# A change to a kernel

A Trainium2 kernel in raw Bass. Each change is traced through the code before it is run; then its result is given, and at the end why.

## The inputs

The reference program's inputs, by name, type and shape:

~~~text
L0_attn_a_x: float32 [4, 1024, 128]
L0_attn_a_Wq: float32 [128, 128]
L0_attn_a_bq: float32 [128]
L0_attn_a_Wk: float32 [128, 128]
L0_attn_a_bk: float32 [128]
L0_attn_a_Wv: float32 [128, 128]
L0_attn_a_bv: float32 [128]
L0_attn_a_Wo: float32 [128, 128]
L0_attn_a_bo: float32 [128]
L0_attn_a_layerscale: float32 [128]
L0_attn_b_Wq: float32 [128, 1024]
L0_attn_b_Wk: float32 [128, 1024]
L0_attn_b_Wv: float32 [128, 1024]
L0_attn_b_Wo: float32 [1024, 128]
L0_ffn_ln_g: float32 [128]
L0_ffn_ln_b: float32 [128]
L0_ffn_router_w: float32 [128, 8]
L0_ffn_eg: float32 [8, 128]
L0_ffn_eb: float32 [8, 128]
L0_ffn_W1: float32 [8, 128, 512]
L0_ffn_b1: float32 [8, 512]
L0_ffn_W2: float32 [8, 128, 512]
L0_ffn_b2: float32 [8, 512]
L0_ffn_Wo: float32 [8, 512, 128]
L0_ffn_bo: float32 [8, 128]
~~~

## The kernel

This version passes the check below. Parts that the changes do not touch are left out, as marked.

~~~python
import math
from contextlib import ExitStack
import concourse.bass as bass
from concourse import mybir
F32 = mybir.dt.float32
F32R = mybir.dt.float32r
ALU = mybir.AluOpType
ACT = mybir.ActivationFunctionType
AX = mybir.AxisListType.X
P = 128
D = 128
BATCH = 4
# ... lines 13 to 44 left out
def sigmoid_attention(nc, X, ident, w, folded, zeros, sorter, plan, choices, shared):
    with ExitStack() as ctx:
        sb = lambda name, shape, dt=F32: ctx.enter_context(nc.sbuf_tensor("a_" + name, shape, dt))
        bank = lambda name: ctx.enter_context(nc.psum_tensor("a_" + name, [P, HALF], F32))
# ... lines 49 to 91 left out
        with nc.allow_non_contiguous_dma("small vectors, once"), nc.Block(no_gpsimd_drain=True) as block:
# ... lines 93 to 135 left out
            def _(pe):
# ... lines 137 to 159 left out
                def scores(b, u):
# ... lines 161 to 213 left out
                for b in range(BATCH):
                    pe.wait_ge(evac, 6 * b + 6)
                    scores(b, 0)
                    for u in range(2 * TPB):
                        if u + 1 < 2 * TPB:
                            scores(b, u + 1)
# ... lines 220 to 496 left out
class Zeros:
    DEEP = 3
    def __init__(self, nc, ctx):
        self.tile = ctx.enter_context(nc.sbuf_tensor("zeros", [P, self.DEEP * WITH_ID], F32))
        self.made = ctx.enter_context(nc.semaphore("zeros_made"))
    def pool(self, pool):
        pool.memset(self.tile[:], 0.0).then_inc(self.made, 1)
class Clear:
# ... lines 505 to 509 left out
    def sync(self, sp, part, parts):
        if part == 0:
            sp.wait_ge(self.zeros.made, 1)
# ... lines 513 to 516 left out
class Fold:
    def __init__(self, sb, sem, w, folded):
# ... lines 519 to 524 left out
        self.vec_loaded, self.made, self.scaled, self.bias_ready = (sem("fold_" + n) for n in ("vec_loaded", "made", "scaled", "bias_ready"))
# ... lines 526 to 566 left out
    def tensor(self, pe, e, bank):
# ... lines 568 to 574 left out
        last.then_inc(self.made, 1)
    def vector(self, dve, chain, e, bank):
# ... lines 577 to 581 left out
        dve.wait_ge(self.made, e + 1)
# ... lines 583 to 589 left out
        self.both = sb(name + "_both", [P, rows, 2])
# ... lines 591 to 625 left out
        self.parts, self.both = sized("parts", [P, TPB, 6]), sized("both", [P, TPB, 2])
# ... lines 627 to 658 left out
        self.before, self.ones = sb("before", [P, P]), sb("ones", [P, P])
# ... lines 660 to 673 left out
        earlier = [(layer, u) for layer in range(self.layer + 1) for u in range(len(UNITS)) if (layer, u) <= (self.layer, n)]
# ... lines 675 to 970 left out
        both = a.picked[:, 0:2, 0:T]
# ... lines 972 to 1045 left out
        self.ended, self.steps = (sb("small_" + n, [P, SMALL_BLOCKS, E8])[:] for n in ("ended", "steps"))
        self.consts, self.ready = sem("small_consts"), sem("small_ready")
    def pool(self, pool):
        imprecise = dict(base=0, channel_multiplier=0, allow_small_or_imprecise_dtypes=True)
        pool.iota(self.number, pattern=[[1, SMALL_BLOCKS]], **imprecise).then_inc(self.consts, 1)
        pool.iota(self.origin, pattern=[[2 * MOST, EXPERTS]], **imprecise).then_inc(self.consts, 1)
        pool.memset(self.base[:, EXPERTS:EXPERTS + 1], float(2 * (PLACES - 1))).then_inc(self.consts, 1)
    def vector(self, dve, chain):
        E8, blocks, ends = EXPERTS, self.plan.blocks, self.plan.ends
        link, tt, ts, stt = chain.link, dve.tensor_tensor, dve.tensor_scalar, dve.scalar_tensor_tensor
        full, small = self.full_ends[:, 1:E8 + 1], self.small_ends[:, 1:E8 + 1]
        base = self.base[:, 0:E8]
        dve.memset(self.full_ends[:, 0:1], 0.0)
        dve.memset(self.small_ends[:, 0:1], 0.0)
        dve.tensor_tensor(small, ends[:, 0:E8], ends[:, E8:2 * E8], ALU.add)
        link(ts(full, ends[:, E8:2 * E8], float(FULL_BLOCKS), None, ALU.min))
        link(stt(small, full, -2.0, small, ALU.mult, ALU.add))
        dve.wait_ge(self.consts, self.N_CONSTS)
        link(tt(base, full, self.full_ends[:, 0:E8], ALU.subtract))
        link(stt(base, base, 2.0, self.small_ends[:, 0:E8], ALU.mult, ALU.subtract))
        link(tt(base, base, self.origin, ALU.add))
        link(tt(self.step, self.base[:, 1:E8 + 1], base, ALU.subtract))
        most = [P, SMALL_BLOCKS, E8]
        link(tt(self.ended, small.unsqueeze(1).to_broadcast(most), self.number.unsqueeze(2).to_broadcast(most), ALU.is_le))
        link(dve.tensor_reduce(self.owner, self.ended, AX, ALU.add))
        link(tt(self.steps, self.ended, self.step.unsqueeze(1).to_broadcast(most), ALU.mult))
        link(dve.tensor_reduce(self.at, self.steps, AX, ALU.add))
        link(tt(self.at, self.at, self.number, ALU.add))
        ts(blocks[:, 0, FULL_BLOCKS:BLOCKS], self.owner, float(E8 - 1), None, ALU.min).then_inc(self.ready, 1)
        ts(blocks[:, 1, FULL_BLOCKS:BLOCKS], self.at, self.base[:, 0:1], float(2 * (PLACES - 1)), ALU.add, ALU.min).then_inc(self.ready, 1)
    def known(self, eng):
        eng.wait_ge(self.ready, 2)
class BesideSlots:
    FIRST, EVERY = 37, 32
    END = 4 * BATCH * 16 // 2
    def __init__(self, sorter, clear, misc, score, table):
        self.sorter, self.clear, self.misc, self.table = sorter, clear, misc, table
        self.banks = [[score[i][:, h * HALF:(h + 1) * HALF] for h in range(2)] for i in range(2)]
    def when(self, sl):
        n, t = divmod(sl - self.FIRST, self.EVERY)
        return (n, t) if 0 <= n < WHOLE else (0, -1)
    def pool(self, pool, sl):
        s, (n, t) = self.sorter, self.when(sl)
        if t == 10:
            s.pool_gain(pool, n)
        if t == 11:
            s.pool_shift(pool, n)
        if t == 26:
            s.pool_number(pool, n, 0, self.clear if n == 0 else None)
            s.pool_scatter(pool, n, 0, 0, 4)
        if t == 27:
            s.pool_scatter(pool, n, 0, 4, 8)
        if n + 1 < WHOLE:
            if t == 30:
                s.pool_number(pool, n, 1)
                s.pool_scatter(pool, n, 1, 0, 4)
            if t == 31:
                s.pool_scatter(pool, n, 1, 4, 8)
        else:
            if t == 28:
                s.pool_number(pool, n, 1)
                s.pool_scatter(pool, n, 1, 0, 1)
            if t == 29:
                s.pool_scatter(pool, n, 1, 1, 2)
            if t == 30:
                s.pool_scatter(pool, n, 1, 2, 8)
    def pool_rest(self, pool, turned):
        s = self.sorter
        pool.wait_ge(turned, 8 * (self.END - 2))
        self.table.pool_consts(pool)
        for n in (3, 4):
            s.pool_number_both(pool, n)
        for n in (3, 4):
            s.pool_scatter_both(pool, n)
        s.pool_end(pool)
    def tensor(self, pe, sl, k, misc_free, last_use):
        s, (n, t) = self.sorter, self.when(sl)
        half = (t - 13) // 4
        if t in (13, 17) and k == 2:
            misc_free()
            s.turn(pe, n, half, self.misc)
            last_use[0] = (s.xfT_ready, s.halves(n) + half + 1)
# ... lines 1128 to 1134 stand in the diff
    def tensor_end(self, pe, sl, k, prob_ready):
        s, bank = self.sorter, self.banks[0]
        if sl == self.END + 2 and k == 1:
            pe.wait_ge(prob_ready, 4 * self.END)
            s.turn(pe, 3, 0, bank[0])
        if sl == self.END + 2 and k == 3:
            s.route(pe, 3, 0, bank[0])
    def tensor_rest(self, pe):
        s = self.sorter
        s.count(pe, 3, self.banks[0][1])
        s.turn(pe, 4, 0, self.banks[1][0])
        s.route(pe, 4, 0, self.banks[1][0])
        s.count(pe, 4, self.banks[1][1])
    def scalar_turned(self, act, sl):
        n, t = self.when(sl)
        if t in (13, 17):
            self.sorter.copy_turned(act, n, (t - 13) // 4, self.misc[:])
    def scalar(self, act, sl):
        s, (n, t) = self.sorter, self.when(sl)
        if t == 4:
            s.root(act, n, 0)
        if t in (7, 8):
            s.scalar_rows(act, n, t - 7)
        if t == 16:
            s.root(act, n, 1)
        if t in (22, 23):
            s.scalar_z(act, n, t - 22)
    def scalar_end(self, act, sl, k):
        s = self.sorter
        if sl == self.END and k == 3:
            s.load_root_table(act, 2)
        if sl == self.END + 1 and k == 2:
            s.root(act, 3, 0)
        if sl == self.END + 2 and k == 2:
            s.copy_turned(act, 3, 0, self.banks[0][0])
        if sl == self.END + 2 and k == 3:
            s.root(act, 3, 1)
    def scalar_rest(self, act):
        s = self.sorter
        s.scalar_z(act, 3, 0)
        s.scalar_second_z(act, 3)
        s.root(act, 4, 0)
        s.copy_turned(act, 4, 0, self.banks[1][0])
        s.root(act, 4, 1)
        s.scalar_z(act, 4, 0)
        s.scalar_second_z(act, 4)
        self.table.scalar(act)
    def vector(self, dve, chain, sl, wo_taken):
        s, (n, t) = self.sorter, self.when(sl)
        if t in (0, 1, 2, 3):
            if t == 0:
                dve.wait_ge(wo_taken, self.EVERY * (n + 1))
            s.pair_statistics(dve, chain, n, 0, t)
        if t == 4:
            s.aggregate(dve, chain, n)
            s.variance(dve, chain, n, 0)
        if t == 5:
            s.inverse(dve, chain, n, 0)
        if t == 6:
            s.correct(dve, chain, n)
        if t in (12, 13, 14, 15):
            s.pair_statistics(dve, chain, n, 1, t - 12)
        if t == 14:
            s.take_logits(dve, n, 0, self.misc)
        if t == 16:
            s.aggregate(dve, chain, n)
            s.variance(dve, chain, n, 1)
        if t == 17:
            s.inverse(dve, chain, n, 1)
        if t == 18:
            s.take_logits(dve, n, 1, self.misc)
            s.correct(dve, chain, n)
        if t == 19:
            s.best_of(dve, chain, n)
            s.ranked(dve, chain, n)
        if t == 20:
            s.first_ranked(dve, chain, n)
            s.pick_first(dve, chain, n)
            s.second_best(dve, chain, n)
        if t == 21:
# ... lines 1215 to 1273 left out
def run_experts(nc, ident, w, folded, sorted_rows, plan, shared, sems, run, tag):
    QB = ROWS // P
    DEEP, AHEAD = ExpertSems.DEEP, ExpertSems.LOADS_DEEP
    with ExitStack() as ctx:
        sb = lambda name, shape, dt=F32: ctx.enter_context(nc.sbuf_tensor(tag + name, shape, dt))
        bank = lambda name: ctx.enter_context(nc.psum_tensor(tag + name, [P, HALF], F32))
# ... lines 1280 to 1292 left out
        turn, py = bank("turn"), bank("py")
# ... lines 1294 to 1317 left out
        with nc.Block(no_gpsimd_drain=True) as block:
            @block.sync
            def _(sp):
# ... lines 1321 to 1339 left out
                def step(t, i):
                    nxt = t + 2
                    if nxt == BLOCKS or nxt == BLOCKS + 1:
                        return
                    e, at = expert(nxt), place(nxt)
                    if nxt >= AHEAD:
                        sp.wait_ge(down_done, blocks_before + nxt - AHEAD + 1)
                    load_weights(nxt, e)
                    if nxt >= AHEAD:
                        sp.wait_ge(turned, blocks_before + nxt - AHEAD + 1)
                    if nxt == AHEAD:
                        sp.wait_ge(x1_taken, chunks_before + 2)
                    if nxt > AHEAD:
                        sp.wait_ge(y_ready, blocks_before + nxt - AHEAD)
                    load_rows(nxt, at)
                    if nxt >= AHEAD:
                        sp.wait_ge(y_ready, blocks_before + nxt - AHEAD + 1)
                    load_bias(nxt, e)
# ... lines 1358 to 1550 left out
HEADS = 16
# ... lines 1552 to 1554 left out
PAIRS = BATCH * HEADS // 2
QT = 2
GT = 2 * QT
GPP = TPB // QT
# ... lines 1559 to 1708 left out
def block_softmax_attention(nc, X, ident, w, choices, folded, zeros, sorter, plan, shared):
    hT_dram = nc.dram_tensor("b_hT", [D, BATCH * SEQ], F32, kind="Internal").ap()
    with ExitStack() as ctx:
        sb = lambda name, shape, dt=F32: ctx.enter_context(nc.sbuf_tensor("b_" + name, shape, dt))
        psum = lambda name, cols: ctx.enter_context(nc.psum_tensor("b_" + name, [P, cols], F32))
        sem = lambda name: ctx.enter_context(nc.semaphore("b_" + name))
        hb = [sb(f"hb{i}", [P, SEQ]) for i in range(2)]
        wqkv = [sb(f"wqkv{i}", [P, 3, P]) for i in range(2)]
        QS = [[sb(f"QS{i}{h}", [P, SEQ], F32R) for h in range(2)] for i in range(2)]
        KH = [[sb(f"KH{i}{h}", [P, SEQ], F32R) for h in range(2)] for i in range(2)]
        KL = [[sb(f"KL{i}{h}", [P, SEQ], F32R) for h in range(2)] for i in range(2)]
        V = [sb(f"V{i}", [P, TPB, P]) for i in range(2)]
        parts = {"q": (sb("q_high", [P, SEQ], F32R), sb("q_low", [P, SEQ], F32R)),
                 "k": (sb("k_high", [P, SEQ], F32R), sb("k_low", [P, SEQ], F32R))}
        wo = sb("wo", [P, HEADS // 2, D])
        clear = Clear(sem, zeros, folded.sorted_rows[1])
        prob = [[sb(f"prob{i}{t}", [P, SEQ]) for t in range(GT)] for i in range(4)]
        bmax = [sb(f"bmax{i}", [P, GT, NB]) for i in range(2)]
        bsum = [sb(f"bsum{i}", [P, GT, NB]) for i in range(2)]
        neg_m = [sb(f"neg_m{i}", [P, GT]) for i in range(2)]
        run_max = sb("run_max", [P, GT, NB])
        run_sum = sb("run_sum", [P, GT, NB])
        fall = sb("fall", [P, GT, NB])
        inv_l = sb("inv_l", [P, GT, NB])
        weight = [sb(f"weight{i}", [P, GT, NB]) for i in range(2)]
        first_low = sb("first_low", [P, GT, NB])
        first_least = sb("first_least", [P, GT, NB])
        last_one = sb("last_one", [P, GT, NB])
        pT_first = [[sb(f"pT0{i}{h}", [P, HALF]) for h in range(2)] for i in range(2)]
        pT_rest = [[sb(f"pT{k}{h}", [P, HALF]) for h in range(2)] for k in range(1, GT)]
        def pT(g, k):
            return pT_rest[k - 1] if k else pT_first[g % 2]
        oT = [sb(f"oT{i}", [P, QT * P]) for i in range(2)]
        score = [psum(f"score{i}", SEQ) for i in range(2)]
        turn = [psum(f"turn{i}", HALF) for i in range(2)]
        acc = psum("acc", HALF)
        misc = psum("misc", HALF)
        first_banks = [misc] + [score[i][:, h * HALF:(h + 1) * HALF] for i in range(2) for h in range(2)] + [acc]
        names = ("loaded", "scored", "max_ready", "prob_ready", "sum_ready", "gap_ready", "fall_ready",
                 "weight_ready", "scaled", "turned", "evac", "pv_done", "o_ready", "wo_done", "wo_taken",
                 "qk_made", "high_only", "high_ready", "qk_taken", "v_made", "v_taken")
        s = {n: sem(n) for n in names}
        (loaded, scored, max_ready, prob_ready, sum_ready, gap_ready, fall_ready,
         weight_ready, scaled, turned, evac, pv_done, o_ready, wo_done, wo_taken,
         qk_made, high_only, high_ready, qk_taken, v_made, v_taken) = (s[n] for n in names)
        q_dealt, k_dealt = ([sem(f"{kind}_dealt{h}") for h in range(2)] for kind in "qk")
        def dealt(eng, kind, h, pairs):
            if kind == "q":
                eng.wait_ge(q_dealt[h], 32 * pairs)
            else:
                eng.wait_ge(k_dealt[h], 64 * pairs)
        mine = lambda name, shape, dt=F32: sb("l_" + name, shape, dt)
        rows, slots_of = mine("rows", [P, TPB, WITH_ID])[:], mine("slots", [P, 2, TPB], mybir.dt.uint32)[:]
        HALF_UNIT = TPB // 2
        numbered = lambda t: t[:, 0:HALF_UNIT * WITH_ID].rearrange("p (t d) -> p t d", d=WITH_ID)
        plain = lambda t: t[:, 0:HALF_UNIT * D].rearrange("p (t d) -> p t d", d=D)
        free, free_next = prob[0], prob[1]
        third_slots = free[2][:, 0:2 * HALF_UNIT].bitcast(mybir.dt.uint32).rearrange("p (k t) -> p k t", k=2)
        sorter.begin(mine, 1, folded.sorted_rows[1], [rows] * WHOLE + [numbered(free[0]), rows[:, 0:HALF_UNIT, :]],
                     [None] * WHOLE + [numbered(free_next[2]), numbered(free_next[3])],
                     [None] * WHOLE + [plain(free[1]), plain(free[3])],
                     [slots_of] * WHOLE + [third_slots, slots_of], [SortArrays(mine, "")] * len(UNITS))
        used = [0]
        def from_prob(name, shape):
            size = math.prod(shape[1:])
            tile, at = free_next[used[0] // SEQ], used[0] % SEQ
            if at + size > SEQ:
                used[0] += SEQ - at
                tile, at = free_next[used[0] // SEQ], 0
            used[0] += size
            assert used[0] <= 2 * SEQ
            part = tile[:, at:at + size]
            return part.rearrange("p (a b) -> p a b", b=shape[2]) if len(shape) == 3 else part
        table = BlockTable(from_prob, sem, sorter, plan, choices.gates)
        late = BesideSlots(sorter, clear, misc, score, table)
        front = Front(sb, sem, X, ident, choices, folded, prob, hb[0], turn, hT_dram)
        flat = lambda t: t[:].rearrange("p t n -> p (t n)")
        Wq, Wk, Wv, Wo = (w["L0_attn_b_" + n] for n in ("Wq", "Wk", "Wv", "Wo"))
        def slots(eng, slot):
            for j in range(PAIRS // 2):
                for r in range(8):
                    slot(j, r, True, 8 * j + r >= LAG)
            for r in range(LAG + 1):
# ... lines 1792 to 1805 stand in the diff
                raw = lambda ap: ap.bitcast(F32)
                def places(i):
                    return (i // (HEADS // 2)) * SEQ, (i % (HEADS // 2)) * P
                def load(par, token, column):
                    sp.dma_start(hb[par][:], hT_dram[:, token:token + SEQ]).then_inc(loaded, 16)
                    load_weights(par, column)
                def load_weights(par, column):
                    for a, W in enumerate((Wq, Wk, Wv)):
                        sp.dma_start(wqkv[par][:, a, :], W[:, column:column + P]).then_inc(loaded, 16)
                def deal_part(kind, par, part):
                    source = parts[kind][part]
                    for h in range(2):
                        mine = slice(h * HD, (h + 1) * HD)
                        if kind == "q":
                            half = slice(part * HD, (part + 1) * HD)
                            sp.dma_start(raw(QS[par][h][half, :]), raw(source[mine, :])).then_inc(q_dealt[h], 16)
                        else:
                            dst = (KH, KL)[part]
                            sp.dma_start(raw(dst[par][h][0:HD, :]), raw(source[mine, :])).then_inc(k_dealt[h], 16)
                            sp.dma_start(raw(dst[par][h][HD:P, :]), raw(source[mine, :])).then_inc(k_dealt[h], 16)
                def deal_head(kind, part, h):
                    mine = slice(h * HD, (h + 1) * HD)
                    source = parts[kind][part]
                    if kind == "q":
                        half = slice(part * HD, (part + 1) * HD)
                        sp.dma_start(raw(QS[0][h][half, :]), raw(source[mine, :])).then_inc(q_dealt[h], 16)
                    else:
                        dst = (KH, KL)[part]
                        sp.dma_start(raw(dst[0][h][0:HD, :]), raw(source[mine, :])).then_inc(k_dealt[h], 16)
                        sp.dma_start(raw(dst[0][h][HD:P, :]), raw(source[mine, :])).then_inc(k_dealt[h], 16)
                def deal_first_pair():
                    sp.wait_ge(high_only, 2)
                    deal_head("q", 0, 0)
                    deal_head("q", 0, 1)
                    sp.wait_ge(qk_taken, 2)
                    deal_head("q", 1, 0)
                    sp.wait_ge(high_only, 4)
                    deal_head("k", 0, 0)
                    sp.wait_ge(qk_taken, 4)
                    deal_head("k", 1, 0)
                    deal_head("q", 1, 1)
                    deal_head("k", 0, 1)
                    deal_head("k", 1, 1)
                def deal(i, kind, par):
                    sp.wait_ge(high_only, 4 * i + (2 if kind == "q" else 4))
                    deal_part(kind, par, 0)
                    sp.wait_ge(qk_taken, 4 * i + (2 if kind == "q" else 4))
                    deal_part(kind, par, 1)
                front.sync_halves(sp)
                load_weights(0, 0)
                for n in range(1, BATCH):
                    front.sync(sp, n)
                sp.dma_start(wo[:], Wo.rearrange("(c p) d -> p c d", p=P)).then_inc(loaded, 16)
                sorter.sync(sp)
                deal_first_pair()
                def pair(i):
                    par = (i + 1) % 2
                    if i > 0:
                        sp.wait_ge(v_made, 2 * i)
                    if i == 0:
                        sp.wait_ge(front.stored, 16)
                    if i + 1 == HEADS // 2:
                        sp.wait_ge(front.stored, 16 * BATCH)
                    load(par, *places(i + 1))
                    deal(i + 1, "q", par)
                    deal(i + 1, "k", par)
                for i in range(PAIRS - 1):
                    pair(i)
                    if i < CLEAR_IN:
                        clear.sync(sp, i, CLEAR_IN)
                for kind in "qk":
                    for h in range(2):
                        dealt(sp, kind, h, PAIRS)
                clear.sync_end(sp)
            @block.tensor
            def _(pe):
                last_use = [None]
                def misc_free():
                    if last_use[0]:
                        pe.wait_ge(*last_use[0])
                def qk_proj(i, par, u, bank=misc):
                    kind, h = u // 2, u % 2
                    if bank is misc:
                        misc_free()
                    if u == 0:
                        pe.wait_ge(loaded, 64 * (i + 1))
                    pe.matmul(bank[:], wqkv[par][:, kind, :], hb[par][:, h * HALF:(h + 1) * HALF],
                              start=True, stop=True).then_inc(qk_made, 1)
                    if bank is misc:
                        last_use[0] = (high_ready, 4 * i + u + 1)
                def v_proj(i, par, h, bank=misc):
                    if bank is misc:
                        misc_free()
                    for t in range(4):
                        last = pe.matmul(bank[:, t * P:(t + 1) * P], hb[par][:, (4 * h + t) * P:(4 * h + t + 1) * P],
                                         wqkv[par][:, 2, :], start=True, stop=True)
                    last.then_inc(v_made, 1)
                    if bank is misc:
                        last_use[0] = (v_taken, 2 * i + h + 1)
                def pv(g, r, kp):
                    par = (r // GPP) % 2
                    pe.wait_ge(evac, 8 * g + 2 * kp + 2)
                    if kp == 0:
                        if not (isinstance(g, int) and g == 0):
                            pe.wait_ge(o_ready, g)
                        pe.wait_ge(v_taken, 2 * (g // GPP) + 2)
                    for kk in range(2):
                        for h in range(2):
                            kt = 2 * kp + kk
                            last = pe.matmul(acc[h * HD:(h + 1) * HD, 0:QT * P], V[par][:, kt, h * HD:(h + 1) * HD],
                                             pT(g, kp)[h][:, kk * QT * P:(kk + 1) * QT * P],
                                             start=kt == 0, stop=kt == TPB - 1)
                    last.then_inc(pv_done, 1)
                def slot(j, r, scores, finish):
                    sl, par = 8 * j + r, r // GPP
                    g, gr = sl - LAG, (r - LAG) % 8
                    before = not (isinstance(sl, int) and sl <= LAG)
                    for k in range(GT):
                        if scores:
                            h, q = k // QT, (r % GPP) * QT + k % QT
                            if k % QT == 0 and (k == 0 or r % GPP == 0):
                                dealt(pe, "q", h, 2 * j + par + 1)
                                dealt(pe, "k", h, 2 * j + par + 1)
                            if not (isinstance(sl, int) and sl == 0 and k < 2):
                                pe.wait_ge(prob_ready, 4 * sl + k - 1)
                            for c in range(2):
                                for n, Kx in enumerate((KH, KL)):
                                    last = pe.matmul(score[k % 2][:, c * HALF:(c + 1) * HALF], QS[par][h][:, q * P:(q + 1) * P],
                                                     Kx[par][h][:, c * HALF:(c + 1) * HALF], start=n == 0, stop=n == 1)
                            last.then_inc(scored, 1)
                        if finish:
                            if k == 0:
                                pe.wait_ge(scaled, 4 * g + 4)
                                if g == 0:
                                    pe.wait_ge(front.copied, 2 * BATCH)
                            for h in range(2):
                                if before or k > 0:
                                    pe.wait_ge(evac, 8 * g + 2 * k + h - 1)
                                for kk in range(2):
                                    for q in range(QT):
                                        last = pe.transpose(turn[h][:, (kk * QT + q) * P:(kk * QT + q + 1) * P],
                                                            prob[gr % 4][h * QT + q][:, (2 * k + kk) * P:(2 * k + kk + 1) * P],
                                                            ident[:])
                                last.then_inc(turned, 1)
                        if k == 0 and before:
                            for kp in range(GT):
                                pv(g - 1, (gr - 1) % 8, kp)
                        if k == 1 and before:
                            misc_free()
                            pe.wait_ge(o_ready, g)
                            hp = ((g - 1) // GPP) % (HEADS // 2)
                            for q in range(QT):
                                last = pe.matmul(misc[:, q * D:(q + 1) * D], oT[(gr - 1) % 2][:, q * P:(q + 1) * P],
                                                 wo[:, bass.ds(hp, 1), :].rearrange("p a d -> p (a d)"), start=True, stop=True)
                            last.then_inc(wo_done, 1)
                            last_use[0] = (wo_taken, g)
# ... lines 1962 to 1975 stand in the diff
                pe.wait_ge(front.copied, 2)
                for u in range(1, 4):
                    qk_proj(0, 0, u, first_banks[u])
                for h in range(2):
                    v_proj(0, 0, h, first_banks[4 + h])
                front.tensor(pe, 1)
                pe.wait_ge(v_taken, 2)
                slots(pe, slot)
                late.tensor_rest(pe)
            @block.scalar
            def _(act):
                def high(i, u, bank=misc):
                    kind, h = "qk"[u // 2], u % 2
                    act.wait_ge(qk_made, 4 * i + u + 1)
                    if i:
                        for head in range(2):
                            dealt(act, kind, head, i)
                    high, whole = (t[:, h * HALF:(h + 1) * HALF] for t in parts[kind])
                    factor = HD ** -0.5 if kind == "q" else 1.0
                    act.activation(high, bank[:], ACT.Copy, scale=factor).then_inc(high_only, 1)
                    act.activation(whole.bitcast(F32), bank[:], ACT.Copy, scale=factor).then_inc(high_ready, 1)
                def v_copy(i, par, h, clear, bank=misc):
                    act.wait_ge(v_made, 2 * i + h + 1)
                    if clear:
                        act.wait_ge(pv_done, 16 * (i - 1))
                    act.activation(V[par][:, 4 * h:4 * h + 4, :].rearrange("p t e -> p (t e)"), bank[:], ACT.Copy).then_inc(v_taken, 1)
                def slot(j, r, scores, finish):
                    sl = 8 * j + r
                    g, gr = sl - LAG, (r - LAG) % 8
                    before = not (isinstance(sl, int) and sl <= LAG)
                    for k in range(GT):
                        if k == 1 and before:
                            act.wait_ge(pv_done, 4 * g)
                            act.activation(oT[(gr - 1) % 2][:], acc[:, 0:QT * P], ACT.Copy).then_inc(o_ready, 1)
                        if finish:
                            for h in range(2):
                                act.wait_ge(turned, 8 * g + 2 * k + h + 1)
                                if g >= (1 if k else 2):
                                    act.wait_ge(pv_done, 4 * g + k - 3 if k else 4 * g - 7)
                                act.activation(pT(g, k)[h][:], turn[h][:], ACT.Copy).then_inc(evac, 1)
                        if k == 2:
                            late.scalar_turned(act, sl)
                        late.scalar_end(act, sl, k)
                        made = projected(j, r, k, scores)
                        if made and made[0] == "qk":
                            high(made[1], made[3])
                        if made and made[0] == "v":
                            v_copy(*made[1:], clear=not (isinstance(made[1], int) and made[1] < 2))
                        if scores:
                            act.wait_ge(max_ready, 4 * sl + k + 1)
                            if k == 0 and sl >= 4:
                                act.wait_ge(turned, 8 * (sl - 3))
                            if k == 0 and 1 <= sl < 4:
                                act.wait_ge(front.stored, 16 * (sl + 1))
                            act.activation(prob[r % 4][k][:], score[k % 2][:], ACT.Exp,
                                           bias=neg_m[r % 2][:, k:k + 1]).then_inc(prob_ready, 1)
                        front.scalar_beside(act, sl, k)
                        if k == 0 and not (isinstance(sl, int) and sl == 0) and (scores or r == 0):
                            act.wait_ge(gap_ready, sl)
                            act.activation(flat(fall), flat(run_max), ACT.Exp).then_inc(fall_ready, 1)
                    late.scalar(act, sl)
                front.load_root_table(act)
                front.half_gates(act, 0)
                front.half_gates(act, 1)
                front.root(act, 0)
                front.gates(act, 1)
                front.gates(act, 2)
                front.copies(act, 0)
                front.gates(act, 3)
                front.root(act, 1)
                for u in range(4):
                    high(0, u, first_banks[u])
                for h in range(2):
                    v_copy(0, 0, h, False, first_banks[4 + h])
                front.root(act, 2)
                front.copies(act, 1)
                front.scalar_rows(act, 2)
                front.root(act, 3)
                slots(act, slot)
                late.scalar_rest(act)
            @block.vector
            def _(dve):
# ... lines 2058 to 2062 left out
                def slot(j, r, scores, finish):
# ... lines 2064 to 2067 left out
                    rest = not first and (scores or r == 0)
                    n, nr = sl - 1, (r - 1) % 8
                    for k in range(GT):
                        if scores:
# ... lines 2072 to 2077 left out
                        if scores:
# ... lines 2079 to 2090 left out
                        if k == 1 and before:
                            q = (gr - 1) % GPP
# ... lines 2093 to 2096 left out
                        if k > 1 and scores:
                            block_sums(sl, r, k - 2)
                        if k == 1 and rest:
                            if not (isinstance(sl, int) and sl < 3 and scores):
# ... lines 2101 to 2131 left out
            def _(pool):
                def low(i, u):
                    kind, h = "qk"[u // 2], u % 2
# ... lines 2135 to 2142 left out
                def slot(j, r, scores, finish):
                    sl = 8 * j + r
                    late.pool(pool, sl)
                    if sl > 0:
                        for k in range(GT):
                            made = projected((sl - 1) // 8, (sl - 1) % 8, k, sl <= groups)
                            if made and made[0] == "qk":
                                pool.wait_ge(gap_ready, sl)
                                low(made[1], made[3])
                    front.pool_beside(pool, sl)
                    for k in range(GT):
                        if (scores or r == 0) and not (isinstance(sl, int) and sl == 0):
# ... lines 2155 to 2162 left out
def program(nc, w, out):
    with ExitStack() as ctx:
# ... lines 2165 to 2170 left out
        sorter = Sorter(lambda name, shape, dt=F32: ctx.enter_context(nc.sbuf_tensor("l_" + name, shape, dt)),
                        lambda name: ctx.enter_context(nc.semaphore("l_" + name)), X, ident, w)
# ... lines 2173 to 2208 left out
~~~

## The check

Each version is built for the chip and then run in the instruction-level simulator with its race detector on. The run must end, and the outputs must be finite and agree with the reference within bounds. A version can fail by a data race, a semaphore race, a deadlock, NaN or inf, wrong values, a read of memory that it has not written, or a refusal by the build. The simulator fills memory that was never written with NaN and refuses most reads of bytes that still belong to an earlier tile.

## Change 1, to the kernel above

~~~diff
--- before.py
+++ after.py
@@ -1128,7 +1128,7 @@
         if t in (13, 17) and k == 3:
             s.route(pe, n, half, self.misc)
             last_use[0] = (s.logits_taken, s.halves(n) + half + 1)
-        if t == 21 and k == 2:
+        if t == 21 and k == 3:
             misc_free()
             s.count(pe, n, self.misc)
             last_use[0] = (s.counts_taken, s.number(n) + 1)
@@ -1792,14 +1792,13 @@
                 slot(PAIRS // 2, r, False, r < LAG)
         groups = 4 * PAIRS
         def projected(j, r, k, scores):
-            if k >= 2 and scores:
-                rr, n = r, k - 2
-            else:
+            if k < 2 or not scores:
                 return None
-            i, par = 2 * j + rr // GPP + 1, (rr // GPP + 1) % 2
+            i, par, n = 2 * j + r // GPP + 1, (r // GPP + 1) % 2, k - 2
             if i == PAIRS:
                 return None
-            return {0: ("qk", i, par, n), 1: ("qk", i, par, 2 + n), 2: None, 3: ("v", i, par, n)}[rr % GPP]
+            return {(0, 0): ("qk", i, par, 0), (0, 1): ("qk", i, par, 1), (1, 0): ("qk", i, par, 2), (2, 0): ("qk", i, par, 3),
+                    (3, 0): ("v", i, par, 0), (3, 1): ("v", i, par, 1)}.get((r % GPP, n))
         with nc.Block(no_gpsimd_drain=True) as block:
             @block.sync
             def _(sp):
@@ -1962,14 +1961,11 @@
                         front.tensor_beside(pe, sl, k)
                         late.tensor(pe, sl, k, misc_free, last_use)
                         late.tensor_end(pe, sl, k, prob_ready)
-                        if k >= 2 and scores and 2 * j + par + 1 < PAIRS:
-                            i, nxt = 2 * j + par, (par + 1) % 2
-                            if r % GPP == 0:
-                                qk_proj(i + 1, nxt, k - 2)
-                            if r % GPP == 1:
-                                qk_proj(i + 1, nxt, k)
-                            if r % GPP == 3:
-                                v_proj(i + 1, nxt, k - 2)
+                        made = projected(j, r, k, scores)
+                        if made and made[0] == "qk":
+                            qk_proj(*made[1:])
+                        if made and made[0] == "v":
+                            v_proj(*made[1:])
                 front.tensor(pe, 0)
                 pe.wait_ge(front.copied, 1)
                 qk_proj(0, 0, 0, first_banks[0])
~~~

### Trace

1. The hunks, in order.
 - Hunk 1: `late.tensor` issues `s.count` into `misc` at `t == 21`, `k == 3` instead of `k == 2`. It touches the `misc` bank, `last_use` and `counts_taken`.
 - Hunk 2: `projected` moves projection u=3 (second half of k) from `r % 4 == 1, k == 3` to `r % 4 == 2, k == 2`. ACT (`high`) and Pool (`low`) read this map.
 - Hunk 3: the PE slot takes its projections from `projected`, so `qk_proj(..., 3)` moves likewise. It touches `misc`, `qk_made`, `high_only` and `high_ready`.

2. Do the new map and the old PE code agree elsewhere?
 - GPP is TPB // QT. `pv` uses eight kt steps and `range(TPB)` appears as `stop=kt == TPB - 1` with four kp, so TPB is 8 and GPP is 4.
 - For j=0, r=0 the map gives i=1, par=1, u=0 and 1 at k=2 and 3. r=1 gives u=2 at k=2. r=2 gives u=3 at k=2. r=3 gives v halves 0 and 1. r=4 gives i=2, par=0.
 - The order u=0,1,2,3 stands, so `qk_made` reaches 4i+u+1 in order and `high` waits for the same value.
 - At j=15, r=4..7, i is 32 = PAIRS, and the map returns None as the old guard did.
 - Argument order: `made[1:]` is (i, par, u), matching `qk_proj(i, par, u)` and `v_proj(i, par, h)`. Closed.

3. Does the later u=3 starve the deals?
 - Pool runs `low` in the slot after the projection, so u=3 of r=2 runs in slot r=3 behind `pool.wait_ge(gap_ready, sl)`.
 - The K deals of that pair are needed by PE at r=4, k=0, through `dealt(pe, "k", h, 2 * j + par + 1)`.
 - At sl=3 Pool waits for `gap_ready` 3. The DVE body of slot 3 handles n = sl-1 = 2 under `rest`. The lines that increment `gap_ready` are left out, but the work is about slot 2 and needs nothing from PE slot 4.
 - SP's `deal` waits for `high_only` 4i+4 and `qk_taken` 4i+4, both reachable by then. No cycle appears in the printed lines.

4. Who else uses `misc` in slots with r % 4 == 2? `when` gives sl = 37 + 32n + t.
 - t=21: sl = 58 for n=0, r=2. The count used to sit at k=2, and it now follows the new u=3 by one k.
 - t=13: sl = 50, r=2. t=17: sl = 54, r=6. Both have r % 4 == 2, and both already use `misc` at k=2 (`s.turn`) and k=3 (`s.route`). These were not moved.

5. The count at sl=58.
 - At k=2 PE runs u=3 of i = 2·7+0+1 = 15 and sets `last_use[0] = (high_ready, 64)`.
 - At k=3 `misc_free()` runs before `s.count`, so it waits for `high_ready` 64, whose ACT copies come at ACT's k=2. PE's k=3 scores are issued before that wait, so ACT is not held by it.
 - The next `misc` user is the wo matmul at slot 59, k=1, behind `misc_free()` on `counts_taken`. The DVE lines that take the counts are left out. With the printed lines, the count is guarded.

6. The turn at sl=50, k=2 (j=6, r=2, i=13).
 - `late.tensor` runs before the projection. It does `misc_free()`, then `s.turn(pe, 0, 0, misc)`, then `last_use[0] = (s.xfT_ready, ...)`.
 - Then `qk_proj(13, 1, 3)` calls `misc_free()`, which waits for `xfT_ready`. ACT supplies that in `late.scalar_turned(act, sl)` at its own k=2, ahead of `high(made[1], made[3])`. No deadlock, and the turned rows are copied out before the projection overwrites them.
 - PE then writes all 512 columns of `misc`, increments `qk_made` to 56, and sets `last_use[0] = (high_ready, 56)`.

7. The route at sl=50, k=3. The lines are:
 `if t in (13, 17) and k == 3:`
 `s.route(pe, n, half, self.misc)`
 with no `misc_free()` in front. `last_use[0]`, still (`high_ready`, 56), is replaced by `logits_taken` without being waited on. In the kernel before the change nothing stood between turn and route, so the bank was already released through the copy to `xfT`.
 Question: does anything else make PE wait until ACT has read projection u=3?
 - ACT reads `misc` twice in `high`: once into `high`, with `high_only`, and once into `whole`, with `high_ready` reaching 56.
 - PE's k=3 scores wait for `prob_ready` 4·50+2 = 202. That is the Exp of k=1, which ACT issues before `high` at k=2. The Exp of k=2 would be 203.
 - PE's k=3 transposes wait for `evac` 8g+2·3+h-1, thus 8g+5 and 8g+6. Those are the two evacuations of ACT's k=2, issued in the `finish` part, also ahead of `high`.
 - `front.tensor_beside` at this slot is left out, as is the body of `s.route`. Route consumes the turned rows, so its natural wait is on `xfT_ready`; step 6 shows that this precedes `high`. Its signature takes n, half and the bank only, and neither the projection index i nor `high_ready` is passed to it.
 No printed wait orders ACT's two reads before route's write.

8. Could the timing hide it?
 - The Trainium skill's PSUM page says that the hardware does not arbitrate when TensorE writes and ScalarE reads one bank and quadrant at once; it raises a collision, and software must guard by bank.
 - PE and ACT have separate instruction streams, and the architecture page states that they synchronise only through semaphores. A score and transpose stretch on PE between the two may let ACT finish in time, but that is duration, not order. A race detector looks for the missing order.
 - If route does land first, `whole` of k would hold logits in some columns, so the race has real consequences.

9. Other trips. sl=54 (r=6, i=14) repeats the pattern with `high_ready` 60. n=1 gives sl 82 and 86, n=2 gives 114 and 118. At 118, j=14, r=6, i=30, still below 32. So every routed half shows it. The wo matmul at k=1 and `v_proj` at r=3 keep `misc_free()`; they would wait for `logits_taken`, which is safe for themselves.

10. Weighing. Operands, shapes and names are legal, and no allocation grows. The unguarded route after the newly placed `qk_proj(i, par, 3)` is on every schedule's path, first at slot 50, and no deadlock is found before it. The count in the first hunk was moved out of the way, while the route at t = 13 and 17 was left relying on adjacency to its turn. The forecast is a data race on the `misc` PSUM bank between PE's route write and ACT's read in `high`. The residual doubt is the unseen body of `route`.

Verdict before the run: it fails with a data race (chance of passing: 6 in 100).

### Result

The version failed with a data race.

~~~text
PsumBankConflict: PSUM bank conflict (core 0): Activation READ(b_misc) and the earlier PE WRITE(b_misc) both use PSUM bank 7, partitions 0-31, and nothing orders them: the earlier instruction is PE instruction #4503 and engine Activation is only synchronized with PE instructions through #4487.
Prior Instruction I-12944 :  PE Matmult out=[dt.float32@b_misc_set+24:[[512, 128], [1, 8]]] in=[dt.float32@b_l_rw_set:[[8, 128], [1, 8]], dt.float32@b_l_xfT_set+384:[[512, 128], [1, 128]]] start_tensor_calc=True stop_tensor_calc=True tile_size=(128, 128) tile_position=(0, 0)  update:S[l_routed]++1
Current Instruction I-22731 : ACT Activation wait:S[b_k_dealt1]>=832 out=[dt.float32r@b_k_high_set+512:[[1024, 128], [1, 512]]] in=[dt.float32@b_misc_set:[[512, 128], [1, 512]], 0, 1, 0] func=ActivationFunctionType.Copy  update:S[b_high_only]++1
~~~

## Trying a fix

Step 7 found it. PE #4503, which updates `l_routed`, is route's write to `b_misc`. ACT reads it for `k_high`+512, u=3; `b_k_dealt1`>=832 is 64·13, so i=13, slot 50. ACT is ordered only through PE #4487. Route must first wait for `high_ready` 56.

~~~diff
--- before.py
+++ after.py
@@ -1127,4 +1127,5 @@
             last_use[0] = (s.xfT_ready, s.halves(n) + half + 1)
         if t in (13, 17) and k == 3:
+            misc_free()
             s.route(pe, n, half, self.misc)
             last_use[0] = (s.logits_taken, s.halves(n) + half + 1)
~~~

At every t = 13 and 17, `last_use` holds the `high_ready` of u=3, so both ACT reads precede route. ACT reaches them at k=2 before its Exp; its waits need only PE work issued earlier, so no cycle appears. The later `misc` users keep `misc_free()`. The count at `k == 3` has its own guard, but the DVE lines that take it are left out; a deadlock there, or another hidden fault, is the remaining risk. Chance of passing: 88 in 100.

The patched version passed the check.

The run confirms that `misc_free()` before `s.route` closes the race without a deadlock; the patched version was not run on a chip. It cures the fault and keeps the change, giving up the overlap of PE's work from route on with ACT's `high`. "its waits need only PE work issued earlier" is false: `high` also calls `dealt`, which waits for SP's DMAs. By the printed lines, running the projection before the turn should also serve, with ACT's order swapped too; that was not run.

## Why change 1 failed

The rule comes from the code: a PE writer of `misc` must come after the bank's last reader, and `misc_free()` waits for that reader through `last_use[0]`. Before the change no projection stood between turn and route, so route needed only its own wait, in left-out lines, likely on `xfT_ready`. By the PSUM page, a TensorE write at the same time as a ScalarE read in one bank and quadrant raises `PSUM_COLLISION` on a chip.

The trace in hindsight. Step 7 decided it, and the message confirms its slot and projection.

Step 9 is false in "every routed half shows it": the six halves of units 0 to 2 do, while `s.route(pe, 3, 0, bank[0])` and `s.route(pe, 4, 0, self.banks[1][0])` use score banks. Step 9 is also false in that `v_proj` would wait for `logits_taken`: the wo matmul at k=1 of the next slot waits for it and sets `last_use[0]` to (`wo_taken`, g), so the first `v_proj` at k=2 waits for `wo_taken`.

Step 2's "`range(TPB)` appears" is false: the printed text is `stop=kt == TPB - 1`. The value 8 holds.

Steps 3, 5 and 7 leaned on left-out lines, namely the DVE body, the counts and the body of `route`. The result settles the doubt about `route`: it holds no wait covering projection 13. The patched version's pass shows that the moved deals and count cause no deadlock or race there.

To carry over. When a write moves in between other uses of its PSUM bank, list every writer of that bank in the new order. Check that each one is ordered after the last reader, by its own wait or by an earlier one, especially a second step that was safe only because it directly followed its first.
